# A change to a kernel

A Trainium2 kernel in raw Bass. Each change is traced through the code before it is run; then its result is given, and at the end why.

## The inputs

From the reference program:

~~~python
kernel_name = 'mk_perceiver_d1_seqx_r2_f82b91'
~~~

The reference program's inputs, by name, type and shape:

~~~text
x: float32 [16, 64, 512]
ctx_1024: float32 [16, 1601, 512]
mask_1x1xSxS2_if1: int32 [1, 1, 64, 1601]
L0_xattn_w_q: float32 [512, 512]
L0_xattn_b_q: float32 [512]
L0_xattn_w_k: float32 [512, 512]
L0_xattn_b_k: float32 [512]
L0_xattn_w_v: float32 [512, 512]
L0_xattn_b_v: float32 [512]
L0_xattn_w_o: float32 [512, 512]
L0_xattn_b_o: float32 [512]
L0_attn_wq: float32 [512, 512]
L0_attn_bq: float32 [512]
L0_attn_wk: float32 [512, 512]
L0_attn_bk: float32 [512]
L0_attn_wv: float32 [512, 512]
L0_attn_bv: float32 [512]
L0_attn_wo: float32 [512, 512]
L0_attn_bo: float32 [512]
L0_attn_rot_cos: float32 [2048, 16]
L0_attn_rot_sin: float32 [2048, 16]
L0_ffn_w_gate: float32 [2048, 512]
L0_ffn_w_up: float32 [2048, 512]
L0_ffn_w_down: float32 [512, 2048]
~~~

## The kernel

This version passes the check below. Parts that the changes do not touch are left out, as marked.

~~~python
from contextlib import ExitStack
import numpy as np
import concourse.bass as bass
import concourse.mybir as mybir
P = 128
B, S, D = 16, 64, 512
H, DK = 16, 32
S2 = 1601
FF = 2048
NC = D // DK
FFN_W = FF * D // 128
KC = D // P
ROWS = B * S
RT = ROWS // P
GROUPS = [range(0, RT // 2), range(RT // 2, RT)]
TILE_AT = [2 * (p % 4) + p // 4 for p in range(RT)]
G = D // P
PAIRS = H // 2
CH = -(-S2 // P)
S2P = S2 + S2 % 2
SB = 4
SW = -(-S2P // (2 * SB)) * 2
S2W = SB * SW
HG = G // 2
VW = D // 2
TILE_CHUNKS = [4, 2, 4, 3]
TILES = len(TILE_CHUNKS)
TILE_OFF = [P * sum(TILE_CHUNKS[:j]) for j in range(TILES)]
TILE_COLS = [min(S2P, TILE_OFF[j] + P * TILE_CHUNKS[j]) - TILE_OFF[j] for j in range(TILES)]
TILE_C0 = [sum(TILE_CHUNKS[:j]) for j in range(TILES)]
TILE_END = [TILE_C0[j] + TILE_CHUNKS[j] for j in range(TILES)]
EARLY_V = range(TILE_C0[2], CH)
LATE_V = range(0, TILE_C0[2])
LAST = CH - 1
PAIRED = S2 % P // S * S
SHARED_FILL = 14
def shared_fills_saved(b):
    return (b + 1) // 2
TILE_ORDER = (2, 0, 1, 3)
def keys_of_tile(j):
    return [("k", j, i) for i in range(HG)]
def value_of(c):
    return ("v", max(j for j in range(TILES) if TILE_C0[j] <= c), c)
FILLS = [keys_of_tile(2) + keys_of_tile(0) + [value_of(c) for c in LATE_V] + keys_of_tile(1) + keys_of_tile(3),
         keys_of_tile(2) + keys_of_tile(0)
         + [f for pair in zip(keys_of_tile(1) + keys_of_tile(3), map(value_of, EARLY_V[0:4])) for f in pair]
         + [value_of(c) for c in EARLY_V[4:]]]
FILL_ENGINES = [["act", "act", "act", "act", "act", "dve", "act", "dve", "act", "dve", "act", "dve", "act", "dve"],
                ["act", "act", "act", "act", "act", "act", "dve", "act", "dve", "act", "dve", "dve", "act", "dve", "act"]]
NF = [len(f) for f in FILLS]
ALL_ENGINES = FILL_ENGINES[0] + FILL_ENGINES[1]
ALL_BANKS = [1, 0, 2, 3, 1, 0, 2, 3, 1, 0, 2, 3, 1, 0] + [1, 0, 3, 2, 1, 0, 3, 2, 1, 3, 1, 1, 0, 2, 3]
TILE_LAST = [max(n for n in range(NF[0]) if FILLS[0][n][1] == j) for j in range(TILES)]
assert FILLS[1][SHARED_FILL][0] == "v" and FILLS[1][SHARED_FILL][2] == LAST and FILL_ENGINES[1][SHARED_FILL] == "act"
assert PAIRED == S and S2 == P * LAST + PAIRED + 1
NE = {e: ALL_ENGINES.count(e) for e in ("act", "dve")}
PARTS = (range(0, 8), range(8, CH))
BANK = 512
BIG = 3.0e38
MASKED = 1.0e9
PADDED = 4.0e9
EPS = 1e-5
QSCALE = float(DK) ** -0.5
MAGIC = 1.5 * 2.0 ** 23
F32 = mybir.dt.float32
F32R = mybir.dt.float32r
BF16 = mybir.dt.bfloat16
I32 = mybir.dt.int32
ALU = mybir.AluOpType
ACT = mybir.ActivationFunctionType
AX = mybir.AxisListType
def chunk_rows(c):
    return min(P, S2 - P * c)
class Ring:
    def __init__(self, banks, engines):
        self.banks, self.engines = banks, engines
    def bank(self, n):
        return self.banks[n % len(self.banks)]
    def emptied(self, n):
        return sum(e == self.engines[n] for e in self.engines[:n + 1])
def build(nc, x, ctx, mask, xw_q, xb_q, xw_k, xb_k, xw_v, xb_v, xw_o, xb_o,
          aw_q, ab_q, aw_k, ab_k, aw_v, ab_v, aw_o, ab_o, rot_c, rot_s,
          w_gate, w_up, w_down, out):
    with ExitStack() as whole:
        def sem(name):
            return whole.enter_context(nc.semaphore(name))
        PS = whole.enter_context(nc.psum_tensor("PS", [P, 8, BANK], F32))
        base = -(-nc.sbuf_base // 32) * 32
        size = (nc.sbuf_usable_end - base) // 32 * 32
        whole.enter_context(nc.sbuf_tensor("slab", [P, size], mybir.dt.uint8))
        class Area:
            def __init__(self, start, end=size):
                self.at, self.end = start, end
            def put(self, name, shape, dt=F32):
                n = int(np.prod(shape[1:])) * (2 if dt == BF16 else 4)
                t = nc.alloc_sbuf_tensor_at(name, shape, dt, offset=base + self.at)
                self.at += -(-n // 32) * 32
                assert self.at <= self.end, (name, self.at, self.end)
                return t
        fixed = Area(0)
        ident = fixed.put("ident", [P, P])
        featT_at = fixed.at
        featT = fixed.put("featT", [P, KC, ROWS])
# ... lines 104 to 116 left out
        kT = one.put("kT", [P, G, S2W])
        v_sb = one.put("v_sb", [P, CH, D])
        kT_end = one.at
        nmask = one.put("nmask", [P, S2W])
        any_key = one.put("any_key", [P, 1])
        any_rep = one.put("any_rep", [P, P])
        row_on = one.put("row_on", [P, S])
        q_now = one.put("q_now", [P, 2, HG, S])
        tick = one.put("tick", [P, SB])
        nmax = one.put("nmax", [P, 4, SB])
# ... lines 127 to 133 left out
        turns_at = one.at
        held = 4 * CH * P
        prob = [Area(turns_at + held * (i + 1)).put(f"prob{i}", [P, CH * P]) for i in range(4)]
        probT = [Area(turns_at + held * i).put(f"probT{i}", [P, HG, CH, S]) for i in range(4)]
        after_turns = turns_at + 5 * held
        pre = Area(turns_at, after_turns)
# ... lines 140 to 145 left out
        rest = Area(after_turns)
        x_hi = Area(kT_at + 4 * HG * S2W, kT_end).put("x_hi", [P, RT, KC, P], F32R)
        ends_hi = rest.put("ends_hi", [P, KC, P], F32R)
        ends_at = rest.at
# ... lines 150 to 237 left out
        prob_ready = sem("prob_ready")
        turned = sem("turned")
        laid = {"act": sem("laid_act"), "dve": sem("laid_dve")}
        pv_done = sem("pv_done")
        o_taken = sem("o_taken")
        FB0 = 4
        OB = 3
        PRE_FILLS = [("x", t, 0) for t in range(RT)] + [("q", g, h) for g in range(G) for h in range(2)] + [("ends", 0, 0)]
        pre_ring = Ring([0, 1, 2], ["dve" if f[0] == "x" or f[2] else "act" for f in PRE_FILLS])
        pre_at = {f: n for n, f in enumerate(PRE_FILLS)}
        PRE_E = {e: pre_ring.engines.count(e) for e in ("act", "dve")}
        def order_of(s, n):
            return s * NF[0] + n
        def fill_count(b, s, n):
            return b * sum(NF) + (NF[1] + order_of(s, n) + 1) - shared_fills_saved(b)
        def emptied_at(b, o):
            e = ALL_ENGINES[o]
            before = FILL_ENGINES[1].count(e)
            saved = shared_fills_saved(b) if e == "act" else 0
            return emptied[e], b * NE[e] + (before + sum(x == e for x in ALL_ENGINES[:o + 1])) - saved
        def emptied_count(b, s, n):
            if s < 0:
                return emptied_at(b - 1, order_of(1, n))
            return emptied_at(b, order_of(s, n))
        def bank_of(s, n):
            return FB0 + ALL_BANKS[order_of(s, n)]
        def bank_emptied(b, s, n):
            o = order_of(s, n)
            same = [m for m in range(len(ALL_BANKS)) if ALL_BANKS[m] == ALL_BANKS[o]]
            if same[0] < o:
                return emptied_at(b, max(m for m in same if m < o))
            if same[-1] == order_of(1, SHARED_FILL) and not shares(b - 1):
                same.pop()
            return emptied_at(b - 1, same[-1])
        def shares(b):
            return b % 2 == 1
        def per_batch(b, n, value):
            return b * n + value
        def split_products(pe, psum, pairs, ready=None):
            n = len(pairs)
            for i, (lh, ll, rh, rl) in enumerate(pairs):
                if ready:
                    ready(i)
                pe.matmul(psum, lh, rh, start=(i == 0), stop=False)
                pe.matmul(psum, lh, rl, start=False, stop=False)
                last = pe.matmul(psum, ll, rh, start=False, stop=(i == n - 1))
            return last
        def pe_fill(pe, b, s, n, first=False, part_ready=None):
            kind, j, i = FILLS[s][n]
            if s == 1 and (kind, i) == ("k", 0) and not part_ready:
                ready = 2 * TILE_ORDER.index(j) + 2
                pe.wait_ge(hi_ready, per_batch(b, 2 * TILES, 2 * TILES + ready))
                pe.wait_ge(lo_ready, per_batch(b, 2 * TILES, 2 * TILES + ready))
            if not first or any(ALL_BANKS[order_of(s, m)] == ALL_BANKS[order_of(s, n)] for m in range(n)):
                pe.wait_ge(*bank_emptied(b, s, n))
            bank = bank_of(s, n)
            if kind == "k":
                g = HG * (1 - s) + i
                gs = slice(g * P, (g + 1) * P)
                mm = split_products(pe, PS[:, bank, 0:TILE_COLS[j]], [
                    (wk_hi[:, k, gs], wk_lo[:, k, gs], c_hi[j][:, k, :], c_lo[j][:, k, :]) for k in range(KC)], part_ready)
            elif i == LAST:
                pe.wait_ge(pair_hi_ready, shared_fills_saved(b) + 1)
                pe.wait_ge(pair_lo_ready, shared_fills_saved(b) + 1)
                mm = split_products(pe, PS[:, bank, :], [
                    (pair_hi[:, k, :], pair_lo[:, k, :], wv_hi[:, k, :], wv_lo[:, k, :]) for k in range(KC)])
            else:
                m = chunk_rows(i)
                cs = slice((i - TILE_C0[j]) * P, (i - TILE_C0[j]) * P + m)
                mm = split_products(pe, PS[0:m, bank, :], [
                    (c_hi[j][:, k, cs], c_lo[j][:, k, cs], wv_hi[:, k, :], wv_lo[:, k, :]) for k in range(KC)])
            mm.then_inc(filled, 1)
        def pe_phase(pe, b, s, fills, rows=None):
            def fill(n):
                if fills:
                    pe_fill(pe, b, s, n)
            def keys_emptied(j):
                for m in range(NF[1 - s]):
                    if FILLS[1 - s][m][0:2] == ("k", j):
                        pe.wait_ge(*emptied_count(b, s - 1, m))
            def scores(n):
                if n == 0:
                    pe.wait_ge(q_ready, per_batch(b, 2, s + 1))
                    pe.wait_ge(o_taken, per_batch(b, 2 * HG, HG * s + 1))
                    keys_emptied(0)
                else:
                    pe.wait_ge(capped, per_batch(b, 8 * SB, 4 * SB * s + 4 * n + 1))
                    if n in (1, 2):
                        keys_emptied(n)
                    else:
                        keys_emptied(3)
                for i in range(4):
                    for h in range(HG):
                        rows = slice(DK * i, DK * i + DK)
                        mm = pe.matmul(PS[S * h:S * h + S, i, 0:SW], q_now[rows, s, h, :],
                                       kT[rows, HG * s + h, n * SW:(n + 1) * SW], start=True, stop=True)
                mm.then_inc(qk_done, 1)
            def turn(i):
                pe.wait_ge(prob_ready, per_batch(b, 8, 4 * s + i + 1))
                if i == 0:
                    pe.wait_ge(capped, per_batch(b, 8 * SB, 4 * SB * (s + 1) + 1))
                else:
                    for e in ("act", "dve"):
                        pe.wait_ge(laid[e], per_batch(b, 16, 8 * s + 2 * i))
                for c in [LAST, *range(LAST)]:
                    part = 0 if c in PARTS[0] else 1
                    for h in range(HG):
                        rows = slice(S * h, S * h + S)
                        at = (c - PARTS[part][0]) * S
                        keys = slice(c * P, min((c + 1) * P, S2P))
                        mm = pe.transpose(PS[0:keys.stop - keys.start, 2 * part + h, at:at + S], prob[i][rows, keys],
                                          ident[rows, rows])
                        if c in (PARTS[0][-1], LAST - 1):
                            mm.then_inc(turned, 1)
            def weigh(h):
                if h == 0:
                    for e in ("act", "dve"):
                        pe.wait_ge(laid[e], per_batch(b, 16, 8 * (s + 1)))
                    if s == 0:
                        for phase, chunks in ((-1, EARLY_V[-3:]), (0, LATE_V[-2:])):
                            for m in range(NF[phase]):
                                if FILLS[phase][m][0] == "v" and FILLS[phase][m][2] in chunks:
                                    if FILLS[phase][m][2] < LAST or shares(b - 1):
                                        pe.wait_ge(*emptied_count(b, phase, m))
                        if not shares(b - 1):
                            pe.wait_ge(pair_moved, 16 * ((b + 1) // 2))
                        pe.wait_ge(end_there, 16 * (b + 1))
                g = HG * s + h
                for c in range(CH):
                    m = chunk_rows(c)
                    for i in range(4):
                        mm = pe.matmul(PS[DK * i:DK * i + DK, OB, S * h:S * h + S],
                                       v_sb[0:m, c, P * g + DK * i:P * g + DK * i + DK],
                                       probT[i][0:m, h, c, :], start=(c == 0), stop=(c == CH - 1))
                mm.then_inc(pv_done, 1)
            if rows:
                for n in range(SB):
                    scores(n)
                    rows(n)
                turn(0)
                rows(4, 0)
                turn(1)
                rows(4, 1)
                turn(2)
                rows(5, 0)
                turn(3)
                rows(5, 1)
                weigh(0)
                rows(6, 0)
                weigh(1)
                rows(6, 1)
                return
            for n in range(SB):
                scores(n)
                fill(n)
            fill(4)
            fill(5)
            turn(0)
            fill(6)
            turn(1)
            fill(7)
            turn(2)
            fill(8)
            turn(3)
            fill(9)
            if s == 0:
                fill(10)
                fill(11)
            weigh(0)
            fill(12 - 2 * s)
            weigh(1)
            for n in range(13 - 2 * s, NF[s]):
                if (s, n) != (1, SHARED_FILL) or shares(b):
                    fill(n)
        def copy(eng_name, eng, dst, src):
            if eng_name == "act":
                return eng.activation(dst, src, ACT.Copy)
            return eng.tensor_copy(dst, src)
        def empty_fill(eng_name, eng, b, s, n, first=False):
            if FILL_ENGINES[s][n] != eng_name:
                return
            kind, j, i = FILLS[s][n]
            src = PS[:, bank_of(s, n), :]
            eng.wait_ge(filled, fill_count(b, s, n))
            if kind == "k":
                g = HG * (1 - s) + i
                if n < 2 and not first:
                    eng.wait_ge(pv_done, per_batch(b, 2 * HG, HG * s + 1))
                dst, src = kT[:, g, TILE_OFF[j]:TILE_OFF[j] + TILE_COLS[j]], src[:, 0:TILE_COLS[j]]
                if eng_name == "act":
                    ins = eng.activation(dst, src, ACT.Identity, bias=bk_col[:, g:g + 1])
                else:
                    ins = eng.tensor_scalar(dst, src, bk_col[:, g:g + 1], None, ALU.add)
            else:
                if not first:
                    eng.wait_ge(pv_done, per_batch(b, 2 * HG, 2 * HG * s + 1))
                if i == LAST:
                    if not first:
                        eng.wait_ge(pair_moved, 16 * ((b + 1) // 2))
                    copy(eng_name, eng, v_sb[0:PAIRED, i, :], src[0:PAIRED, :])
                    ins = copy(eng_name, eng, v_pair[P - PAIRED:P, :], src[P - PAIRED:P, :])
                else:
                    ins = copy(eng_name, eng, v_sb[:, i, :], src)
            ins.then_inc(emptied[eng_name], 1)
        def split(eng_name, eng, b, j, first=False):
            for half in range(2):
                ks = slice(half * KC // 2, (half + 1) * KC // 2)
                hi = c_hi[j][:, ks, :]
                if eng_name == "act":
                    if not first:
                        eng.wait_ge(filled, fill_count(b, 0, TILE_LAST[j]))
                    eng.wait_ge(c_loaded[j], per_batch(b, 16, 32))
                    eng.activation(hi, c_raw[j][:, ks, :], ACT.Copy).then_inc(hi_ready, 1)
                else:
                    eng.wait_ge(hi_ready, per_batch(b, 2 * TILES, 2 * TILES + 2 * TILE_ORDER.index(j) + half + 1))
                    eng.tensor_tensor(c_lo[j][:, ks, :], c_raw[j][:, ks, :], hi.bitcast(F32),
                                      ALU.subtract).then_inc(lo_ready, 1)
        def split_pair(eng_name, eng, b):
            n = shared_fills_saved(b) + 1
            if eng_name == "act":
                eng.wait_ge(pair_loaded, 32 * n)
                eng.activation(pair_hi[:, :, :], pair_raw[:, :, :], ACT.Copy).then_inc(pair_hi_ready, 1)
            else:
                eng.wait_ge(pair_hi_ready, n)
                eng.tensor_tensor(pair_lo[:, :, :], pair_raw[:, :, :], pair_hi[:, :, :].bitcast(F32),
                                  ALU.subtract).then_inc(pair_lo_ready, 1)
        def lay(eng_name, eng, b, s, i):
            h = 0 if eng_name == "act" else 1
            for part in range(2):
                cs = PARTS[part]
                eng.wait_ge(turned, per_batch(b, 32, 16 * s + 4 * i + 2 * part + h + 1))
                copy(eng_name, eng, probT[i][:, h, cs[0]:cs[-1] + 1, :].rearrange("p c n -> p (c n)"),
                     PS[:, 2 * part + h, 0:len(cs) * S]).then_inc(laid[eng_name], 1)
        def act_phase(act, b, s, fills, tiles):
            def empty(n):
                if fills:
                    empty_fill("act", act, b, s, n)
            def raise_exp(i):
                act.wait_ge(capped, per_batch(b, 8 * SB, 4 * SB * s + 4 * (SB - 1) + i + 2))
                act.activation(prob[i][:, 0:S2W], prob[i][:, 0:S2W], ACT.Exp, scale=-1.0, bias=nmax[:, i, SB - 1:SB],
                               accum_out=rsum[:, i:i + 1]).then_inc(exp_done, 1)
            empty(0)
            empty(1)
            if tiles and s == 1:
                split("act", act, b, 3)
                if shares(b):
                    split_pair("act", act, b)
            empty(2)
            empty(3)
            raise_exp(0)
            raise_exp(1)
            if not fills:
                lay("act", act, b, s, 0)
                raise_exp(2)
                lay("act", act, b, s, 1)
                raise_exp(3)
                lay("act", act, b, s, 2)
                lay("act", act, b, s, 3)
                return
            empty(4)
            raise_exp(2)
            if s == 1:
                lay("act", act, b, s, 0)
            raise_exp(3)
            if s == 0:
                lay("act", act, b, s, 0)
                empty(6)
            lay("act", act, b, s, 1)
            if tiles and s == 0:
                split("act", act, b, 2)
            lay("act", act, b, s, 2)
            if s == 0:
                empty(8)
            lay("act", act, b, s, 3)
            if tiles and s == 0:
                split("act", act, b, 0)
            if s == 0:
                empty(10)
                empty(12)
                if tiles:
                    split("act", act, b, 1)
            else:
                empty(5)
                empty(7)
                empty(9)
                empty(12)
                if shares(b):
                    empty(SHARED_FILL)
        def copy_q(dve, b, s):
            dve.tensor_tensor(q_now[:, s, :, :], featT[:, HG * s:HG * s + HG, bass.ds(b * S, S)],
                              row_on[:, :].unsqueeze(1).to_broadcast([P, HG, S]), ALU.mult).then_inc(q_ready, 1)
        def dve_phase(dve, b, s, fills, tiles, more, rows=None, moments=None):
            def empty(n):
                if fills:
                    empty_fill("dve", dve, b, s, n)
            def cap(n):
                dve.wait_ge(qk_done, per_batch(b, 2 * SB, SB * s + n + 1))
                if n == 0:
                    dve.wait_ge(pv_done, per_batch(b, 2 * HG, HG * s + 1))
                else:
                    dve.wait_ge(capped, per_batch(b, 8 * SB, 4 * SB * s + 4 * n + 1))
                dve.memset(tick[:, n:n + 1], 0.0)
                keys_of = slice(n * SW, (n + 1) * SW)
                for i in range(4):
                    dve.tensor_tensor_reduce(prob[i][:, keys_of], PS[:, i, 0:SW], nmask[:, keys_of], 1.0,
                                             nmax[:, i, n - 1:n] if n else BIG, ALU.add, ALU.min,
                                             nmax[:, i, n:n + 1]).then_inc(capped, 1)
            def normalise(i):
                dve.wait_ge(exp_done, per_batch(b, 8, 4 * s + i + 1))
                dve.reciprocal(rinv[:, i:i + 1], rsum[:, i:i + 1]).then_inc(rinv_ready, 1)
                dve.wait_ge(rinv_ready, per_batch(b, 8, 4 * s + i + 1))
                dve.tensor_scalar(prob[i][:, 0:S2W], prob[i][:, 0:S2W], rinv[:, i:i + 1], None, ALU.mult).then_inc(prob_ready, 1)
            def take_outputs_of():
                dve.wait_ge(pv_done, per_batch(b, 2 * HG, HG * (s + 1) + 1))
                for h in range(HG):
                    g = HG * s + h
                    dve.tensor_scalar(featT[:, g, bass.ds(b * S, S)], PS[:, OB, S * h:S * h + S],
                                      bv_col[:, g:g + 1], None, ALU.add).then_inc(o_taken, 1)
            for n in range(SB):
                if rows and n == SB - 1:
                    rows(0)
                cap(n)
            normalise(0)
            normalise(1)
            if rows:
                rows(1)
                lay("dve", dve, b, s, 0)
                normalise(2)
                lay("dve", dve, b, s, 1)
                rows(2)
                normalise(3)
                lay("dve", dve, b, s, 2)
                rows(3)
                lay("dve", dve, b, s, 3)
                rows(4)
                rows(5)
                moments()
                take_outputs_of()
# ... lines 576 to 615 left out
        def load_tile(sp, b, j):
            cols = slice(TILE_OFF[j], TILE_OFF[j] + TILE_COLS[j])
            src = ctx[b, :, :, cols] if isinstance(b, int) else \
                ctx[bass.ds(b, 1), :, :, cols].rearrange("o p k c -> p (o k) c")
            sp.dma_start(c_raw[j][:, :, :], src).then_inc(c_loaded[j], 16)
        def load_pair(sp, b):
            for i in range(2):
                sp.dma_start(pair_raw[:, :, i * PAIRED:(i + 1) * PAIRED],
                             ctx[b + i, :, :, P * LAST:P * LAST + PAIRED]).then_inc(pair_loaded, 16)
        def place_last_rows(sp, b):
            if b % 2 == 1:
                sp.dma_start(v_sb[0:PAIRED, LAST, :], v_pair[P - PAIRED:P, :]).then_inc(pair_moved, 16)
            sp.dma_start(v_sb[PAIRED:PAIRED + 1, LAST, :], v_ends[b:b + 1, :]).then_inc(end_there, 16)
        def empty_pre(name, eng, f):
            n = pre_at[f]
            if pre_ring.engines[n] != name:
                return
            src = PS[:, pre_ring.bank(n), :]
            eng.wait_ge(pre_filled, n + 1)
            if f[0] == "ends":
# ... lines 636 to 650 left out
        LN_STEPS = 7
        def layernorm_moments(dve, tiles, ready, src, stat, step):
            for t in tiles:
                ready(t)
                dve.bn_stats(stat[:, t, :], src[:, t, :]).then_inc(step, 1)
        def layernorm_stats(dve, tiles, ready, src, stat, mv, r, step, sqrt_sem):
            layernorm_moments(dve, tiles, ready, src, stat, step)
            layernorm_scale(dve, tiles, stat, mv, r, step, sqrt_sem)
        def layernorm_scale(dve, tiles, stat, mv, r, step, sqrt_sem):
            before, group = tiles[0], tiles[0] // len(tiles)
            n = before + group * LN_STEPS
            ts = slice(before, before + len(tiles))
            n += len(tiles)
            dve.wait_ge(step, n)
            for t in tiles:
# ... lines 666 to 680 left out
        def layernorm_sqrt(act, tiles, r, step, sqrt_sem):
            before, group = tiles[0], tiles[0] // len(tiles)
            ts = slice(before, before + len(tiles))
            act.wait_ge(step, before + group * LN_STEPS + len(tiles) + 2)
            act.activation(r[1][:, ts], r[0][:, ts], ACT.Sqrt).then_inc(sqrt_sem, 1)
        aw_loaded = {n: sem("aw_loaded_" + n) for n in ("xo", "v", "q", "k", "o", "small")}
# ... lines 687 to 701 left out
        turned2, pT2_ready, pv2_done, o2_taken = (sem(n) for n in ("turned2", "pT2_ready", "pv2_done", "o2_taken"))
        raw_loaded = [[sem(f"raw_loaded_{n}{half}") for half in range(2)] for n in ("gate", "up", "down")]
        wpart_ready, wsum_ready, wtot_ready, wmean_step = (
            sem(n) for n in ("wpart_ready", "wsum_ready", "wtot_ready", "wmean_step"))
# ... lines 706 to 711 left out
        SMALL_LOADS = [(bias_rep["xo"], xb_o), (bias_rep["v"], ab_v), (bias_rep["o"], ab_o), (bq_c, ab_q),
                       (bk_c, ab_k), (rc, rot_c), (rs, rot_s)]
        SMALLS = len(SMALL_LOADS)
        v_scratch = nc.dram_tensor("v_scratch", [ROWS, D], F32).ap()
        RAW_WEIGHTS = (w_gate, w_up, w_down)
        LAST_KEYS = range(NC // 2 - 2, NC // 2)
        TAIL = [("y", p, "dve") for p in range(RT)] + [("h", p, "act") for p in GROUPS[0]]
# ... lines 719 to 723 left out
        SHARED = len(TAIL)
        TAIL += [("v", p, "dve") for p in GROUPS[1]]
        TAIL += [("o", p, "act") for p in GROUPS[0]] + [("w", 2, "dve")] + [("z", p, "dve") for p in GROUPS[0]]
        ALONE = len(TAIL)
# ... lines 728 to 742 left out
        TAIL_ENGINES = [f[2] for f in TAIL]
        TAIL_BANKS = [4 + n % 4 if n < SHARED else 6 + n % 2 if n < ALONE else (n - ALONE) % 8
                      for n in range(len(TAIL))]
        at2 = {f[:2]: n for n, f in enumerate(TAIL)}
        KV_READ = fill_count(B - 1, 0, NF[0] - 1)
        VALUES_READ = fill_count(B - 1, 0, max(n for n in range(NF[0]) if FILLS[0][n][0] == "v"))
        STEPS = 2 * PAIRS
        OCT = H // 2
        def emptied2_by(n):
            e = TAIL_ENGINES[n]
            return emptied2[e], sum(x == e for x in TAIL_ENGINES[:n + 1])
        def place(st):
            pair, j = divmod(st, 4)
            u, octet = divmod(pair, 2)
            return u, octet, j
        def rows_of(p):
            return slice(TILE_AT[p] * P, TILE_AT[p] * P + P)
        def half_rows(p):
            return slice(p % 4 * P, p % 4 * P + P)
        def fill2(pe, kind, i, half=None):
            n = at2[(kind, i)]
            bank = PS[:, TAIL_BANKS[n], :]
            if half != 1:
                same = [m for m in range(n) if TAIL_BANKS[m] == TAIL_BANKS[n]]
                if same:
                    pe.wait_ge(*emptied2_by(same[-1]))
                elif TAIL_BANKS[n] >= FB0:
                    pe.wait_ge(*emptied_at(B - 1, max(o for o in range(NF[0]) if FB0 + ALL_BANKS[o] == TAIL_BANKS[n])))
            part = range(KC) if half is None else range(2 * half, 2 * half + 2)
            def chunks4(lhs, rhs):
                for k in part:
                    mm = pe.matmul(bank, lhs(k), rhs(k), start=(k == 0), stop=(k == KC - 1))
                return mm
# ... lines 776 to 781 left out
            elif kind == "h":
                pe.wait_ge(h_ready, i + 1)
                for k in range(KC):
                    mm = pe.transpose(bank[:, k * P:(k + 1) * P], h_sb[:, i, k * P:(k + 1) * P], ident[:, :])
            elif kind == "v":
                if i == 0:
                    pe.wait_ge(aw_loaded["v"], 16)
                if half != 1:
                    pe.wait_ge(*emptied2_by(at2[("h", i)]))
                mm = chunks4(lambda k: featT[:, k, rows_of(i)], lambda k: aw["v"][:, k, :])
# ... lines 792 to 807 left out
            elif kind == "o":
                if i in (GROUPS[0][0], GROUPS[1][0]):
                    pe.wait_ge(o2_taken, STEPS // 2 * (i // 4 + 1))
                for k in range(KC):
                    mm = pe.transpose(bank[:, k * P:(k + 1) * P], o_sb[:, i, k * P:(k + 1) * P], ident[:, :])
            elif kind == "z":
                if i == 0:
                    pe.wait_ge(aw_loaded["o"], 16)
                if half != 1:
                    pe.wait_ge(*emptied2_by(at2[("o", i)]))
                mm = chunks4(lambda k: oT[i // 4][:, k, half_rows(i)], lambda k: aw_out[:, k, :])
# ... lines 819 to 840 left out
            else:
                if i == 0:
                    pe.wait_ge(tern_ready, 12)
                for c in range(FF // P) if half is None else range(8 * half, 8 * half + 8):
                    if c % 8 == 0:
                        pe.wait_ge(*emptied2_by(at2[("g", (i, c // 8))]))
                    mm = pe.matmul(bank, gqT[i % 2][:, c, :], tern_down[:, c * D:(c + 1) * D],
                                   start=(c == 0), stop=(c == FF // P - 1))
            if half != 0:
                mm.then_inc(filled2, 1)
        def pe_tail(pe):
            def self_scores(m):
# ... lines 853 to 858 left out
                for hh in range(OCT):
                    for j in (j0, j0 + 1):
                        for i in range(2):
                            at = ((2 * u + i) * H + OCT * octet + hh) * 4
                            mm = pe.matmul(PS[S * i:S * i + S, j - j0, hh * S:hh * S + S],
                                           q2[DK * j:DK * j + DK, at:at + 4, :].rearrange("p r c -> p (r c)"),
                                           k2[DK * j:DK * j + DK, at:at + 4, :].rearrange("p r c -> p (r c)"),
                                           start=True, stop=True)
                mm.then_inc(s2_done, 1)
            def self_turn(st):
                pe.wait_ge(exp2_done, st + 1)
                if st >= 2:
                    pe.wait_ge(pT2_ready, st - 1)
                src = p2[st % 2][:, :, :].rearrange("p a k -> p (a k)")
                for q in range(4):
                    mm = pe.transpose(PS[:, 2 + st % 2, q * P:(q + 1) * P], src[:, q * P:(q + 1) * P], ident[:, :])
                mm.then_inc(turned2, 1)
            def self_weigh(st):
# ... lines 877 to 887 left out
                for q in range(4):
                    for par in range(2):
                        for i in range(2):
                            keys = slice(S * par, S * par + S)
                            mm = pe.matmul(PS[S * i:S * i + S, 4 + par, q * (DK + 1):(q + 1) * (DK + 1)],
                                           pT2[st % 2][keys, q, S * i:S * i + S],
                                           v2[keys, u, 2 * j + i, 4 * octet + q, :], start=True, stop=True)
                mm.then_inc(pv2_done, 1)
            def attend(u, fills):
# ... lines 897 to 899 left out
                for st in range(first, last + 1):
# ... lines 901 to 905 left out
                    if st != last - 1:
                        h = min(st - first + 1, 7)
                        fill2(pe, *fills[h // 2], h % 2)
            for kind, i, _ in TAIL[RT - 1:SHARED]:
# ... lines 910 to 926 left out
        def act_empty(act, kind, i):
            n = at2[(kind, i)]
            src = PS[:, TAIL_BANKS[n], :]
            act.wait_ge(filled2, n + 1)
            if kind == "h":
# ... lines 932 to 962 left out
        def act_tail(act):
            def sum_weights(i, q):
                act.wait_ge(raw_loaded[i][q // 2], 16)
                dst = terns_of[i][:, q % 3 * FF:(q % 3 + 1) * FF]
                if q == 3:
                    act.wait_ge(wpart_ready, 4 * i + 1)
                act.activation(dst, raw[:, q * FF:(q + 1) * FF], ACT.Abs,
                               accum_out=wpart[:, i, q:q + 1]).then_inc(wpart_ready, 1)
            def attend(u):
                first, last = STEPS // 2 * u, STEPS // 2 * (u + 1) - 1
                for st in range(first, last + 2):
# ... lines 974 to 976 left out
                    if st > first:
                        t = st - 1
                        act.wait_ge(turned2, t + 1)
                        if t >= 2:
                            act.wait_ge(pv2_done, t - 1)
                        act.activation(pT2[t % 2][:, :, :].rearrange("p q c -> p (q c)"), PS[:, 2 + t % 2, :],
                                       ACT.Copy).then_inc(pT2_ready, 1)
                    if st in (2, 3, 4, 5):
                        sum_weights(2, st - 2)
            def round_rows(tiles):
                act.wait_ge(quant_step, 7 + 10 * (tiles[0] // 4))
                for p in tiles:
                    row = h3[:, p, :]
                    act.activation(row, row, ACT.Copy, scale=qs[:, p:p + 1], bias=MAGIC).then_inc(rounded, 1)
# ... lines 991 to 1014 left out
            layernorm_sqrt(act, GROUPS[1], r2, ln3_step, ln3_sqrt)
            for n in range(at2[("gate", (0, 0))], len(TAIL)):
                kind, i, e = TAIL[n]
                if e != "act":
# ... lines 1019 to 1034 left out
        def pool_tail(pool):
# ... lines 1036 to 1040 left out
            pool.memset(v2[:, :, :, :, DK:DK + 1], 1.0).then_inc(v2_ones, 1)
            pool.tensor_copy(ident_b[:, :], ident[:, :]).then_inc(ident_b_ready, 1)
            pool.memset(ones[:, :], 1.0).then_inc(ones_there, 1)
            for i in range(3):
# ... lines 1045 to 1050 left out
                for q in range(4):
                    part = raw[:, q * FF:(q + 1) * FF]
                    pool.tensor_scalar(part, part, wscale[:, i:i + 1], MAGIC, ALU.mult, ALU.add).then_inc(w_scaled, 1)
        def dve_empty(dve, kind, i):
            n = at2[(kind, i)]
            src = PS[:, TAIL_BANKS[n], :]
            if kind == "y":
                dve.wait_ge(xo_added, i + 1)
# ... lines 1059 to 1074 left out
        def dve_tail(dve):
            def total_weights(i):
                dve.wait_ge(wpart_ready, 4 * i + 4)
                dve.tensor_reduce(wsum[:, i:i + 1], wpart[:, i, :], AX.X, ALU.add).then_inc(wsum_ready, 1)
            def mean_weight(i):
                dve_empty(dve, "w", i)
                dve.wait_ge(*emptied2_by(at2[("w", i)]))
                dve.reciprocal(wscale[:, i:i + 1], wmean[:, i:i + 1]).then_inc(wmean_step, 1)
            def ternary(i, q):
                part = slice(q * FF, (q + 1) * FF)
                dve.wait_ge(w_scaled, 4 * i + q + 1)
                dve.tensor_scalar(terns_of[i][:, part], raw[:, part], -MAGIC, 1.0, ALU.add, ALU.min).then_inc(w_taken, 1)
                dve.wait_ge(w_taken, 4 * i + q + 1)
                dve.tensor_scalar(terns_of[i][:, part], terns_of[i][:, part], -1.0, None,
                                  ALU.max).then_inc(tern_ready, 1)
            def added_rows(first):
                return lambda p: dve.wait_ge(*emptied2_by(at2[(first, p)]))
            def normalise2(tiles):
                layernorm_scale(dve, tiles, st2, mv2, r2, ln2_step, ln2_sqrt)
                for p in tiles:
                    dve.tensor_scalar(h_sb[:, p, :], x_res[:, p, :], mv2[:, p, 0:1], r2[4][:, p:p + 1],
                                      ALU.subtract, ALU.mult).then_inc(h_ready, 1)
# ... lines 1097 to 1121 left out
            def take_output2(st):
                u, octet, j = place(st)
                dve.wait_ge(pv2_done, st + 1)
                sums = PS[:, 4:6, 0:4 * (DK + 1)].rearrange("p a (q d) -> p a q d", d=DK + 1)
                rl = rl2[:, st % 2, :].rearrange("p (a q) -> p a q", a=2)
                dve.reciprocal(rl, sums[:, :, :, DK]).then_inc(rl2_ready, 1)
                dve.wait_ge(rl2_ready, st + 1)
                o = o_sb[:, 4 * u + j, OCT * DK * octet:OCT * DK * (octet + 1)].rearrange(
                    "p (q a d) -> p a q d", a=2, d=DK)
                dve.tensor_tensor(o, sums[:, :, :, 0:DK], rl.unsqueeze(3).to_broadcast([P, 2, 4, DK]),
                                  ALU.mult).then_inc(o2_taken, 1)
            def attend(u):
                first, last = STEPS // 2 * u, STEPS // 2 * (u + 1) - 1
                for st in range(first, last + 1):
                    bank = PS[:, st % 2, :].rearrange("p (a k) -> p a k", k=S)
                    dve.wait_ge(s2_done, st // 2 + 1)
                    dve.tensor_reduce(m2[:, st % 2, :], bank, AX.X, ALU.max).then_inc(max2_ready, 1)
# ... lines 1139 to 1161 left out
            def row_peaks(ts):
                dve.wait_ge(h3_ready, ts.stop)
                dve.tensor_reduce(am[:, ts], h3[:, ts, :], AX.X, ALU.max,
                                  apply_absolute_value=True).then_inc(quant_step, 1)
            def row_scales(ts, base):
                dve.wait_ge(quant_step, base + 1)
                dve.tensor_scalar(am[:, ts], am[:, ts], 1e-5, None, ALU.max).then_inc(quant_step, 1)
                dve.wait_ge(quant_step, base + 2)
                dve.reciprocal(qs[:, ts], am[:, ts]).then_inc(quant_step, 1)
                dve.tensor_scalar(dq[:, ts], am[:, ts], 1.0 / 127.0, None, ALU.mult).then_inc(quant_step, 1)
                dve.wait_ge(quant_step, base + 4)
                dve.tensor_scalar(qs[:, ts], qs[:, ts], 127.0, None, ALU.mult).then_inc(quant_step, 1)
                dve.tensor_scalar(dq_gate[:, ts], dq[:, ts], wmean[:, 0:1], None, ALU.mult).then_inc(quant_step, 1)
                dve.tensor_scalar(dq_up[:, ts], dq[:, ts], wmean[:, 1:2], None, ALU.mult).then_inc(quant_step, 1)
                dve.wait_ge(quant_step, base + 7)
            def normalise3(tiles):
                for p in tiles:
                    dve.tensor_scalar(h3[:, p, :], x_res[:, p, :], mv2[:, p, 0:1], r2[4][:, p:p + 1],
                                      ALU.subtract, ALU.mult).then_inc(h3_ready, 1)
            def quantise(tiles):
                for p in tiles:
                    dve.wait_ge(rounded, p + 1)
                    dve.tensor_scalar(hq[p][:, :], h3[:, p, :], -MAGIC, 127.0, ALU.add, ALU.min).then_inc(quantised, 1)
            def quantise_gated(t):
                dve.wait_ge(grounded, 2 * t + 2)
                if t >= 2:
                    dve.wait_ge(filled2, at2[("g", (t - 2, 1))] + 1)
                dve.tensor_scalar(gq[t % 2][:, :], gated[t % 2][:, :], -MAGIC, 127.0, ALU.add,
                                  ALU.min).then_inc(gquantised, 1)
            layernorm_moments(dve, GROUPS[0], added_rows("z"), x_res, st2, ln3_step)
            layernorm_scale(dve, GROUPS[0], st2, mv2, r2, ln3_step, ln3_sqrt)
            normalise3(GROUPS[0])
            row_peaks(slice(0, 4))
            row_scales(slice(0, 4), 0)
            for p in GROUPS[1][0:2]:
                dve_empty(dve, "z", p)
# ... lines 1198 to 1202 left out
            layernorm_scale(dve, GROUPS[1], st2, mv2, r2, ln3_step, ln3_sqrt)
            for n in range(at2[("gate", (0, 0))], len(TAIL)):
                kind, t, e = TAIL[n]
                if e != "dve":
                    continue
                src = PS[:, TAIL_BANKS[n], :]
                if kind == "g":
                    t, m = t
# ... lines 1211 to 1227 left out
                if t == 1:
                    row_peaks(slice(4 + i, 5 + i))
                if t == 3 and i == 1:
                    quantise(GROUPS[1][2:4])
# ... lines 1232 to 1237 left out
                if i == FF // BANK - 1:
# ... lines 1239 to 1255 left out
                    if t == RT - 1:
                        first, second = slice(0, FF // 2), slice(FF // 2, FF)
                        dve.wait_ge(grounded, 2 * t + 1)
                        dve.tensor_scalar(row[:, first], row[:, first], qs2[:, t:t + 1], MAGIC, ALU.mult,
# ... lines 1260 to 1262 left out
                        dve.tensor_scalar(gq[t % 2][:, first], row[:, first], -MAGIC, 127.0, ALU.add,
                                          ALU.min).then_inc(gquantised, 1)
                        dve.wait_ge(half_rounded["act"], 1)
                        dve.tensor_scalar(gq[t % 2][:, second], row[:, second], -MAGIC, 127.0, ALU.add,
                                          ALU.min).then_inc(gquantised, 1)
                    if t == 0:
                        normalise3(GROUPS[1][i:i + 1])
                    if t == 1:
                        row_scales(slice(4, 8), 10)
                    if t == 2:
                        quantise(GROUPS[1][0:2])
        def sync_tail(sp):
# ... lines 1275 to 1285 left out
            sp.wait_ge(o_taken, B * G + 1)
            def load_weights(i, half):
                cols = slice(2 * FF * half, 2 * FF * (half + 1))
                sp.dma_start(raw[:, cols], RAW_WEIGHTS[i][:, cols]).then_inc(raw_loaded[i][half], 16)
            for half in range(2):
                load_weights(0, half)
            sp.wait_ge(filled2, at2[("y", RT - 1)] + 1)
            sp.dma_start(aw_out[:, :, :], aw_o).then_inc(aw_loaded["o"], 16)
# ... lines 1294 to 1296 left out
            def load_values(p):
                u, j = p // 4, p % 4
                sp.wait_ge(v_stored[p % 2], 16 * (p // 2 + 1))
                for par in range(2):
                    sp.dma_start(v2[S * par:S * par + S, u, 2 * j:2 * j + 2, :, 0:DK].rearrange("p i q d -> p (i q) d"),
                                 v_keys[u, par, :, j]).then_inc(v2_loaded[u], 16)
            def store_values(p):
                sp.wait_ge(*emptied2_by(at2[("v", p)]))
                sp.dma_start(v_rows[TILE_AT[p]], vst[p % 2][:, :]).then_inc(v_stored[p % 2], 16)
            for group in GROUPS:
# ... lines 1307 to 1311 left out
                if group[0] == 0:
                    for i in (1, 2):
                        for half in range(2):
                            sp.wait_ge(w_taken, 4 * i - 2 + 2 * half)
                            load_weights(i, half)
            out_rows = out.rearrange("(t p) d -> t p d", p=P)
            for t in range(RT):
# ... lines 1319 to 1323 left out
        def _(sp):
            sp.dma_start(w_raw[0][:, 0:2, :], xw_k[:, 0:2, :]).then_inc(w_first, 16)
            cols = slice(TILE_OFF[2], TILE_OFF[2] + TILE_COLS[2])
            sp.dma_start(c_raw[2][:, 0:2, :], ctx[0, :, 0:2, cols]).then_inc(c_first, 16)
            sp.dma_start(w_raw[0][:, 2:4, :], xw_k[:, 2:4, :]).then_inc(w_loaded[0], 16)
# ... lines 1329 to 1340 left out
            for half in range(2):
                sp.dma_start(nmask[64 * half:64 * half + 64, 0:S2].bitcast(I32), mask).then_inc(mask_loaded, 16)
            sp.wait_ge(ends_padded, 1)
            for k in range(KC):
# ... lines 1345 to 1348 left out
            for b in range(B - 1):
# ... lines 1350 to 1352 left out
                for j in TILE_ORDER:
                    sp.wait_ge(filled, fill_count(b, 0, TILE_LAST[j]))
                    load_tile(sp, b + 1, j)
                sp.wait_ge(pv_done, per_batch(b, 2 * HG, 2 * HG + 1))
                place_last_rows(sp, b + 1)
            sync_tail(sp)
        @block.gpsimd
        def _(pool):
            pool.memset(ident[:, :], 0.0).then_inc(ident_zero, 1)
            pool.wait_ge(ident_zero, 1)
            pool.affine_select(out=ident[:, :], in_=ident[:, :], compare_op=ALU.not_equal, fill=1.0,
# ... lines 1364 to 1366 left out
            pool.memset(nmask[:, S2:S2W], PADDED).then_inc(pads_ready, 1)
            pool.wait_ge(pre_filled, len(PRE_FILLS))
            pool.memset(kT[:, :, S2P:S2W], 0.0)
            for i in range(4):
# ... lines 1371 to 1374 left out
        def _(act):
            def w_high(i, count, dst):
                act.wait_ge(w_loaded[i], count)
                act.activation(dst[:, :, :], w_raw[i][:, :, :], ACT.Copy).then_inc(w_hi_ready, 1)
            def empty(n):
                empty_fill("act", act, -1, 1, n, first=True)
            def xq(*fs):
                for f in fs:
                    empty_pre("act", act, f)
# ... lines 1384 to 1414 left out
            act.wait_ge(pv_done, 1)
            act.activation(row_on[:, :], PS[:, OB, 0:S], ACT.Copy).then_inc(o_taken, 1)
            for b in range(B - 1):
                act_phase(act, b, 0, True, True)
# ... lines 1419 to 1423 left out
        def _(dve):
            def w_low(i, count, dst, hi):
                dve.wait_ge(w_hi_ready, count)
                dve.tensor_tensor(dst[:, :, :], w_raw[i][:, :, :], hi[:, :, :].bitcast(F32),
                                  ALU.subtract).then_inc(w_lo_ready, 1)
            def empty(n):
                empty_fill("dve", dve, -1, 1, n, first=True)
            def xq(*fs):
                for f in fs:
                    empty_pre("dve", dve, f)
            def row_stats(tiles):
                layernorm_stats(dve, tiles, lambda t: dve.wait_ge(x_loaded, 16), x_n, stat, mv, rt_,
                                ln_step, ln_sqrt)
            def normalise_rows(tiles):
                for t in tiles:
                    dve.tensor_scalar(x_n[:, t, :], x_n[:, t, :], mv[:, t, 0:1], rt_[4][:, t:t + 1],
                                      ALU.subtract, ALU.mult).then_inc(x_normed, 1)
            def prepare_mask():
                dve.wait_ge(mask_loaded, 32)
                dve.tensor_scalar(nmask[:, 0:S2], nmask[:, 0:S2].bitcast(I32), 0.0, MASKED, ALU.is_equal,
                                  ALU.mult).then_inc(mask_step, 1)
                dve.wait_ge(mask_step, 1)
                dve.tensor_reduce(any_key[:, :], nmask[:, 0:S2], AX.X, ALU.min).then_inc(mask_step, 1)
                dve.wait_ge(mask_step, 2)
                dve.tensor_scalar(any_key[:, :], any_key[:, :], 0.0, None, ALU.is_equal).then_inc(mask_step, 1)
                dve.wait_ge(mask_step, 3)
                dve.wait_ge(ones_ready, 1)
                dve.tensor_scalar(any_rep[:, :], any_rep[:, :], any_key[:, 0:1], None, ALU.mult).then_inc(capped, 1)
            for half in range(2):
                ks = slice(2 * half, 2 * half + 2)
                dve.wait_ge(w_hi_ready, half + 1)
                dve.tensor_tensor(wk_lo[:, ks, :], w_raw[0][:, ks, :], wk_hi[:, ks, :].bitcast(F32),
                                  ALU.subtract).then_inc(w_lo_ready, 1)
                dve.wait_ge(hi_ready, half + 1)
                dve.tensor_tensor(c_lo[2][:, ks, :], c_raw[2][:, ks, :], c_hi[2][:, ks, :].bitcast(F32),
                                  ALU.subtract).then_inc(lo_ready, 1)
# ... lines 1460 to 1496 left out
        def _(pe):
            def fills(first, last):
                for n in range(first, last + 1):
                    pe_fill(pe, -1, 1, n, first=True)
            def pre_bank(n):
                if n >= 3:
                    e = pre_ring.engines[n - 3]
                    pe.wait_ge(pre_emptied[e], pre_ring.emptied(n - 3))
                return pre_ring.bank(n)
            def turn_rows():
                for t in range(RT):
                    bank = pre_bank(pre_at[("x", t, 0)])
                    pe.wait_ge(x_normed, t + 1)
                    for k in range(KC):
                        mm = pe.transpose(PS[:, bank, k * P:(k + 1) * P], x_n[:, t, k * P:(k + 1) * P], ident[:, :])
                    mm.then_inc(pre_filled, 1)
# ... lines 1513 to 1525 left out
            def half_there(k):
                if k % 2 == 0:
                    for ready in (w_hi_ready, hi_ready, w_lo_ready, lo_ready):
                        pe.wait_ge(ready, k // 2 + 1)
# ... lines 1530 to 1544 left out
            pe.wait_ge(capped, 1)
            pe.matmul(PS[:, OB, 0:S], any_rep[0:S, :], ident[0:S, 0:S], start=True, stop=True).then_inc(pv_done, 1)
            pe.wait_ge(pre_emptied["act"], PRE_E["act"])
            pe.wait_ge(pre_emptied["dve"], PRE_E["dve"])
# ... lines 1549 to 1554 left out
def kernel(**inputs):
# ... lines 1556 to 1558 left out
    def columns(w, k):
        return np.ascontiguousarray(w.T.reshape(k, P, w.shape[0]).transpose(1, 0, 2))
    def by_group(v):
        return np.ascontiguousarray(v.reshape(G, P).T)
    def by_chunk(v):
        return np.ascontiguousarray(np.tile(v.reshape(NC, DK).T, (4, 1)))
    def rows(v):
        return np.ascontiguousarray(np.broadcast_to(v, (P, D)))
    def rotary(r):
        return np.ascontiguousarray(np.tile(np.repeat(r[S], 2), 4).reshape(P, 1))
    ctx = np.zeros((B, P, KC, S2P), a["ctx_1024"].dtype)
    ctx[:, :, :, 0:S2] = a["ctx_1024"].transpose(0, 2, 1).reshape(B, KC, P, S2).transpose(0, 2, 1, 3)
    laid = {
        "x": np.ascontiguousarray(a["x"].reshape(ROWS, D)),
        "ctx": ctx,
        "mask": np.ascontiguousarray(a["mask_1x1xSxS2_if1"].reshape(S, S2)),
        "xw_q": columns(a["L0_xattn_w_q"], KC), "xb_q": by_group(a["L0_xattn_b_q"]),
        "xw_k": columns(a["L0_xattn_w_k"], KC), "xb_k": by_group(a["L0_xattn_b_k"]),
# ... lines 1577 to 1588 left out
    args = [nc.dram_tensor("in_" + n, v.shape, mybir.dt.from_np(v.dtype), kind="ExternalInput").ap()
            for n, v in laid.items()]
    out = nc.dram_tensor("out_rows", (ROWS, D), F32, kind="ExternalOutput").ap()
# ... lines 1592 to 1595 left out
~~~

## The check

Each version is built for the chip and then run in the instruction-level simulator with its race detector on. The run must end, and the outputs must be finite and agree with the reference within bounds. A version can fail by a data race, a semaphore race, a deadlock, NaN or inf, wrong values, a read of memory that it has not written, or a refusal by the build. The simulator fills memory that was never written with NaN and refuses most reads of bytes that still belong to an earlier tile.

## Change 1, to the kernel above

~~~diff
--- before.py
+++ after.py
@@ -54,7 +54,6 @@
 assert FILLS[1][SHARED_FILL][0] == "v" and FILLS[1][SHARED_FILL][2] == LAST and FILL_ENGINES[1][SHARED_FILL] == "act"
 assert PAIRED == S and S2 == P * LAST + PAIRED + 1
 NE = {e: ALL_ENGINES.count(e) for e in ("act", "dve")}
-PARTS = (range(0, 8), range(8, CH))
 BANK = 512
 BIG = 3.0e38
 MASKED = 1.0e9
@@ -340,14 +339,13 @@
                     for e in ("act", "dve"):
                         pe.wait_ge(laid[e], per_batch(b, 16, 8 * s + 2 * i))
                 for c in [LAST, *range(LAST)]:
-                    part = 0 if c in PARTS[0] else 1
-                    for h in range(HG):
-                        rows = slice(S * h, S * h + S)
-                        at = (c - PARTS[part][0]) * S
-                        keys = slice(c * P, min((c + 1) * P, S2P))
-                        mm = pe.transpose(PS[0:keys.stop - keys.start, 2 * part + h, at:at + S], prob[i][rows, keys],
-                                          ident[rows, rows])
-                        if c in (PARTS[0][-1], LAST - 1):
+                    keys = slice(c * P, min((c + 1) * P, S2P))
+                    at = (c + 1) % CH * S // 2
+                    for j in range(4):
+                        rows = slice(S // 2 * j, S // 2 * (j + 1))
+                        mm = pe.transpose(PS[0:keys.stop - keys.start, j, at:at + S // 2],
+                                          prob[i][rows, keys], ident[rows, rows])
+                        if c == LAST - 1:
                             mm.then_inc(turned, 1)
             def weigh(h):
                 if h == 0:
@@ -368,7 +366,7 @@
                     for i in range(4):
                         mm = pe.matmul(PS[DK * i:DK * i + DK, OB, S * h:S * h + S],
                                        v_sb[0:m, c, P * g + DK * i:P * g + DK * i + DK],
-                                       probT[i][0:m, h, c, :], start=(c == 0), stop=(c == CH - 1))
+                                       probT[i][0:m, h, (c + 1) % CH, :], start=(c == 0), stop=(c == CH - 1))
                 mm.then_inc(pv_done, 1)
             if rows:
                 for n in range(SB):
@@ -463,11 +461,11 @@
                                   ALU.subtract).then_inc(pair_lo_ready, 1)
         def lay(eng_name, eng, b, s, i):
             h = 0 if eng_name == "act" else 1
-            for part in range(2):
-                cs = PARTS[part]
-                eng.wait_ge(turned, per_batch(b, 32, 16 * s + 4 * i + 2 * part + h + 1))
-                copy(eng_name, eng, probT[i][:, h, cs[0]:cs[-1] + 1, :].rearrange("p c n -> p (c n)"),
-                     PS[:, 2 * part + h, 0:len(cs) * S]).then_inc(laid[eng_name], 1)
+            for half in range(2):
+                j = 2 * h + half
+                eng.wait_ge(turned, per_batch(b, 32, 16 * s + 4 * i + j + 1))
+                copy(eng_name, eng, probT[i][:, h, :, S // 2 * half:S // 2 * (half + 1)],
+                     PS[:, j, 0:CH * S // 2].rearrange("p (c n) -> p c n", n=S // 2)).then_inc(laid[eng_name], 1)
         def act_phase(act, b, s, fills, tiles):
             def empty(n):
                 if fills:
~~~

### Trace

1. The diff, hunk by hunk.
 - Constants: `PARTS` is deleted.
 - `turn`: each key chunk is transposed as four 32-row blocks j into PSUM bank j at column `(c + 1) % CH * S // 2`; `turned` is incremented only at c == LAST - 1.
 - `weigh`: `probT[i]` is read at chunk slot `(c + 1) % CH`.
 - `lay`: each engine copies banks 2h and 2h+1 into interleaved query halves of `probT[i][:, h]`; the `turned` thresholds change, while `laid` still gets two increments per call and engine.

2. Constants. S2 = 1601 gives CH = 13, LAST = 12, S2P = 1602, SW = 402, S2W = 1608. The printed uses of `PARTS` were in `turn` and `lay`, and both are rewritten. `dve_phase` is partly left out, but its printed calls go through `lay`. No printed line still needs the name.

3. `turn` indices. The expression evaluates left to right as `(((c + 1) % 13) * 64) // 2`. For c = 12 it gives 0, for c = 0 it gives 32, for c = 5 it gives 192, for c = 11 it gives 384. The last range ends at 416, inside a 512-column bank. The 13 ranges are disjoint. Keys for c = 12 are 1536 to 1602, which is 66 columns, so the output is partitions 0 to 65; every other chunk fills 128 partitions.

4. Are the operands legal? `prob[i][rows, keys]` and `ident[rows, rows]` both start at partition 32j, that is 0, 32, 64 or 96. The Trainium skill, TensorE page, allows tile positions at those four starts. `scores` already takes 32-row operands from `slice(DK * i, DK * i + DK)`, including 96. Contraction is 32, the identity is 32 by 32, the output is at most 128 by 32 in fp32. The identity block on the diagonal has ones, because `ident` is a full 128 by 128 identity. Shapes agree.

5. Can different row tiles meet in one PSUM bank? The PSUM page of the Trainium skill warns that two row tiles writing one bank and quadrant at the same time collide. Row block j writes only bank j, for every c, so concurrent blocks hit four separate banks. `scores` also put row tile i in bank i, and `turn(0)` waits for `capped` at 4*SB*(s+1)+1, which follows all those reads. `weigh` uses bank OB = 3 only after `laid` reaches 8(s+1) on both engines. The collision question closes.

6. `turned` counts. Formerly c = 7 and c = 11 with two h each gave four per turn. Now c = 11 with j = 0..3 gives four per turn, hence 16 per phase and 32 per batch, matching `per_batch(b, 32, ...)`. For b = 0, s = 0, i = 0 the thresholds are 1, 2 for act and 3, 4 for dve. For s = 1, i = 3 they are 29, 30 and 31, 32. For b = 15, s = 1, i = 3, dve's last is 512, the total. Increment j sits on the last write into bank j. The TensorE page states that matmuls complete in program order, so count 4i+j+1 covers all 13 writes to bank j. All increments come from one queue.

7. Does a reader meet PE in a bank? After act is released for bank 0, PE may still write banks 1 to 3 at c = 11, which are other banks. Before the next turn PE waits `laid[e]` at 8s + 2i for both engines; each `lay` gives two, so at i = 1 it needs 2, after both copies. For the next phase, `scores(0)` waits `o_taken`, which follows `pv_done`, which follows the final `laid` waits. The bank swap between act (formerly 0 and 2, now 0 and 1) and dve (now 2 and 3) is therefore covered.

8. Does `lay` read unwritten PSUM? It reads all 128 partitions of columns 0 to 415. Columns 32 to 415 are written by chunks 0 to 11 on all partitions. Columns 0 to 31 on partitions 66 to 127 are not written by the transposes. `scores` wrote columns 0 to 401 of banks 0 to 3 on both 64-partition halves, so these cells hold finite old scores. Had LAST stayed at slot 12, columns 402 to 415 might have lacked such data; slot 0 avoids that. The transpose clears bits, not data. `weigh` then uses only `0:m` with m = 65 for c = 12, so the stale rows never enter a sum.

9. `lay` layout. Prob rows are 64h + query. Block j = 2h + half starts at row 64h + 32*half, hence queries 32*half onward. Destination `probT[i][:, h, :, 32*half:32*half+32]` is [P, 13, 32] with chunk step 64; source `"p (c n) -> p c n"` is [P, 13, 32] from 416 columns. Shapes match, both are fp32, the source is PSUM and the destination SBUF, which ScalarE and VectorE may access. The two halves interleave without overlapping; act and dve own distinct h blocks.

10. `weigh` mapping. Slot `(c + 1) % 13` holds chunk c: c = 0 reads slot 1, c = 11 reads slot 12, c = 12 reads slot 0. This is `at // 32`. The v_sb index remains c, so keys and values stay paired.

11. Aliasing. `held` = 6656 bytes; `probT[i]` starts at held*i and `prob[i]` at held*(i+1), so `probT[i]` covers `prob[i-1]`. Could `lay(i)` overwrite rows still being transposed? Its threshold is above 4i, so all of turn i-1 has completed. `prob[i]`, read by the current turn, is a separate area. Reuse by the next `cap(0)` waits `pv_done`. Closed.

12. Progress. PE needs nothing from `lay(i)` inside turn i, and only `laid` before turn i+1. The later first increment delays copies without adding a cycle.

13. Weighing: no fault was met. The riskiest access is the full-partition read of slot 0, closed by the `scores` matmul into `PS[S * h:S * h + S, i, 0:SW]`; the next is the four row tiles, closed by bank index j. The forecast is a pass, with a small residue for omitted lines and the build's view of 32-row transposes.

Verdict before the run: it passes the check (chance of passing: 88 in 100).

### Result

The version passed the check. It also gave the right result on a Trainium2 chip.

## Why change 1 passed

A near version read memory that it had not written, or went out of bounds:

~~~text
RuntimeError: Attempt to read data for psum tensor PS (id: 1) accessed memory that's partially uninitialized
~~~

From that version to this one:

~~~diff
--- before.py
+++ after.py
@@ -341,7 +341,8 @@
                 for c in [LAST, *range(LAST)]:
                     keys = slice(c * P, min((c + 1) * P, S2P))
+                    at = (c + 1) % CH * S // 2
                     for j in range(4):
                         rows = slice(S // 2 * j, S // 2 * (j + 1))
-                        mm = pe.transpose(PS[0:keys.stop - keys.start, j, c * S // 2:(c + 1) * S // 2],
+                        mm = pe.transpose(PS[0:keys.stop - keys.start, j, at:at + S // 2],
                                           prob[i][rows, keys], ident[rows, rows])
                         if c == LAST - 1:
@@ -366,5 +367,5 @@
                         mm = pe.matmul(PS[DK * i:DK * i + DK, OB, S * h:S * h + S],
                                        v_sb[0:m, c, P * g + DK * i:P * g + DK * i + DK],
-                                       probT[i][0:m, h, c, :], start=(c == 0), stop=(c == CH - 1))
+                                       probT[i][0:m, h, (c + 1) % CH, :], start=(c == 0), stop=(c == CH - 1))
                 mm.then_inc(pv_done, 1)
             if rows:
~~~

The easiest place to break is the full-partition read in `lay`. It copies `PS[:, j, 0:CH * S // 2]`, 416 columns on all 128 partitions, but the last chunk's transpose writes only 66 partitions (keys 1536 to 1602).

The near version put that chunk at `c * S // 2`, columns 384 to 415. On partitions 66 to 127 only older data stands there, and `scores` writes just columns 0 to 401, since SW = 402. Columns 402 to 415 then depend on earlier use. Bank 3 is likely the one refused, because before the tail the printed code gives it only `scores`, turns and the narrow `OB` outputs; banks 0 to 2 also held the full-width x transposes. The message names `PS`, not the bank or instruction.

The line `at = (c + 1) % CH * S // 2` moves chunk 12 to columns 0 to 31. `scores` has written those on both 64-partition halves, and the full chunks cover 32 to 415. `weigh` follows with `(c + 1) % CH` and takes only `0:m`, m = 65, so the stale rows enter no sum. The rule comes from the stated check and the message: no read of unwritten memory.

The kernel before the change put the last chunk in banks 2 and 3 at columns 256 to 319, also below 402.

The four row tiles stay in separate banks, so no two of them write one bank at the same time, which the Trainium skill's PSUM page warns against.

The trace in hindsight. The forecast was right. Step 8 decided it: it saw that partitions 66 to 127 of the last chunk's slot need older data, and that slot 12 "might have lacked such data" in columns 402 to 415, which fits the near version's message. The result settles the residue of step 13, the build's acceptance of 32-row transposes at rows 0, 32, 64 and 96; the chip run gave the right result too. Step 2 rested partly on left-out lines of `dve_phase`, for any further use of `PARTS`.

To carry over. When a repacked PSUM layout is copied out on all partitions, check that the slot of the short last chunk lies in columns that an earlier write filled on the remaining partitions, and that the consumer uses the same slot order and skips those rows.
